# Spreading the early layer-norm squares over the attention phase and moving the first MLP pieces' preparation forward

A Trainium2 kernel in raw Bass, reviewed for correctness before it was run.

## The reference

~~~python
import numpy as np
import jax
import jax.numpy as jnp
def _softmax(x, axis=-1):
    return jax.nn.softmax(x, axis=axis)
def _gelu(x):
    return jax.nn.gelu(x, approximate=True)
def _silu(x):
    return jax.nn.silu(x)
def _sigmoid(x):
    return jax.nn.sigmoid(x)
def _layernorm(x, axis=-1, eps=1e-05):
    m = jnp.mean(x, axis=axis, keepdims=True)
    v = jnp.var(x, axis=axis, keepdims=True)
    return (x - m) / jnp.sqrt(v + eps)
def _scatter_add(tgt, idx, src, axis=0):
    return tgt.at[idx].add(src)
def _segment_sum(src, seg, n):
    return jax.ops.segment_sum(src, seg, n)
kernel_name = 'mk_xattn_ffn_d1_seqx_r8_70d7e3'
def setup_inputs(seed: int=0):
    np.random.seed(seed)
    _w = jnp.asarray
    def _rec_inputs():
        import jax
        import jax.numpy as jnp
        _rk = jax.random.key(seed)
        x = -0.0003929 + 0.9999 * jax.random.normal(jax.random.fold_in(_rk, 1), (128, 64, 128), jnp.float32)
        _lenS = 64 - jax.random.randint(jax.random.fold_in(_rk, 7), (128,), 0, max(1, 64 // 4) + 1, jnp.int32)
        _lenS2 = 64 - jax.random.randint(jax.random.fold_in(_rk, 8), (128,), 0, max(1, 64 // 4) + 1, jnp.int32)
        _ctx_1024P = jax.random.normal(jax.random.fold_in(_rk, 11), (128, 16, 128), jnp.float32)
        _ctx_1024c = jax.random.dirichlet(jax.random.fold_in(_rk, 511), 0.3 * jnp.ones((16,), jnp.float32), (128, 64))
        _ctx_1024t = jnp.einsum('bsk,bkd->bsd', _ctx_1024c, _ctx_1024P)
        _ctx_1024t = _ctx_1024t * jax.lax.rsqrt(jnp.mean(jnp.square(_ctx_1024t)) + 1e-12) * 0.953939
        ctx_1024 = 2.81802e-05 + 1.00001 * (_ctx_1024t + 0.3 * jax.random.normal(jax.random.fold_in(_rk, 611), (128, 64, 128), jnp.float32))
        return (x, ctx_1024)
    x, ctx_1024 = _rec_inputs()
    def _L0_xattn_setup():
        import jax, jax.numpy as jnp
        import numpy as np
        EPS = 1e-08
        LN_EPS = 1e-05
        def _layernorm(x, g, b):
            mu = jnp.mean(x, axis=-1, keepdims=True)
            var = jnp.var(x, axis=-1, keepdims=True)
            return (x - mu) * jax.lax.rsqrt(var + LN_EPS) * g + b
        def _prob(x):
            x = jnp.tanh(x) * 0.499 + 0.5
            return jnp.clip(x / (jnp.sum(x, axis=-1, keepdims=True) + EPS), EPS)
        key = jax.random.key(seed)
        ks = jax.random.split(key, 8)
        B, N, D = (8, 256, 128)
        H = 4 * D
        s = 0.02
        return {'q': jax.random.normal(ks[0], (B, N, D), jnp.float32), 'k': jax.random.normal(ks[1], (B, N, D), jnp.float32), 'v': jax.random.normal(ks[2], (B, N, D), jnp.float32), 'W_diff': jax.random.normal(ks[3], (D, D), jnp.float32) * s, 'b_diff': jnp.zeros((D,), jnp.float32), 'ln_g': jnp.ones((D,), jnp.float32), 'ln_b': jnp.zeros((D,), jnp.float32), 'W1': jax.random.normal(ks[4], (H, D), jnp.float32) * s, 'b1': jnp.zeros((H,), jnp.float32), 'W2': jax.random.normal(ks[5], (D, H), jnp.float32) * s, 'b2': jnp.zeros((D,), jnp.float32)}
    _L0_xattn_all = _L0_xattn_setup()
    _L0_xattn_in = {k: v for k, v in _L0_xattn_all.items() if k in ('W_diff', 'b_diff', 'ln_g', 'ln_b', 'W1', 'b1', 'W2', 'b2')}
    del _L0_xattn_all
    def _L0_ffn_setup():
        import jax, jax.numpy as jnp
        import numpy as np
        FP8_MAX = 448.0
        SCALE = 1.0
        _FP8_DTYPE = getattr(jnp, 'float8_e4m3fn', jnp.float16)
        def quantize_e4m3(t, scale):
            return jnp.clip(t / scale, -FP8_MAX, FP8_MAX).astype(_FP8_DTYPE)
        key = jax.random.key(seed)
        kx, kw = jax.random.split(key)
        B, N, C, F = (8, 512, 128, 128)
        x = jax.random.normal(kx, (B, N, C), dtype=jnp.float32)
        weight = jax.random.normal(kw, (F, C), dtype=jnp.float32) * 0.02
        bias = jnp.zeros((F,), dtype=jnp.float32)
        return {'x': x, 'weight': weight, 'bias': bias}
    _L0_ffn_all = _L0_ffn_setup()
    _L0_ffn_in = {k: v for k, v in _L0_ffn_all.items() if k in ('weight', 'bias')}
    del _L0_ffn_all
    return {'x': x, 'ctx_1024': ctx_1024, 'L0_xattn_W_diff': _L0_xattn_in['W_diff'], 'L0_xattn_b_diff': _L0_xattn_in['b_diff'], 'L0_xattn_ln_g': _L0_xattn_in['ln_g'], 'L0_xattn_ln_b': _L0_xattn_in['ln_b'], 'L0_xattn_W1': _L0_xattn_in['W1'], 'L0_xattn_b1': _L0_xattn_in['b1'], 'L0_xattn_W2': _L0_xattn_in['W2'], 'L0_xattn_b2': _L0_xattn_in['b2'], 'L0_ffn_weight': _L0_ffn_in['weight'], 'L0_ffn_bias': _L0_ffn_in['bias']}
def reference(x, ctx_1024, L0_xattn_W_diff, L0_xattn_b_diff, L0_xattn_ln_g, L0_xattn_ln_b, L0_xattn_W1, L0_xattn_b1, L0_xattn_W2, L0_xattn_b2, L0_ffn_weight, L0_ffn_bias):
    import jax
    import jax.numpy as jnp
    def _L0_xattn_ref(q, k, v, W_diff, b_diff, ln_g, ln_b, W1, b1, W2, b2):
        import jax, jax.numpy as jnp
        import numpy as np
        EPS = 1e-08
        LN_EPS = 1e-05
        def _layernorm(x, g, b):
            mu = jnp.mean(x, axis=-1, keepdims=True)
            var = jnp.var(x, axis=-1, keepdims=True)
            return (x - mu) * jax.lax.rsqrt(var + LN_EPS) * g + b
        def _prob(x):
            x = jnp.tanh(x) * 0.499 + 0.5
            return jnp.clip(x / (jnp.sum(x, axis=-1, keepdims=True) + EPS), EPS)
        D = q.shape[-1]
        q_prob = _prob(q)
        k_prob = _prob(k)
        log_ratio = jnp.log(q_prob) - jnp.log(k_prob)
        sid = jnp.einsum('bnd,bmd->bnm', q_prob - k_prob, log_ratio)
        sid_sim = -sid
        attn = jax.nn.softmax(sid_sim / D ** 0.5, axis=-1)
        attn_feat = jnp.einsum('bnm,bmd->bnd', attn, v)
        f_diff = (v - attn_feat) @ W_diff.T + b_diff + q
        h = _layernorm(f_diff, ln_g, ln_b)
        mlp = jax.nn.gelu(h @ W1.T + b1, approximate=False) @ W2.T + b2
        out = mlp + f_diff
        return _layernorm(out, ln_g, ln_b)
    def _L0_ffn_ref(x, weight, bias):
        import jax, jax.numpy as jnp
        import numpy as np
        FP8_MAX = 448.0
        SCALE = 1.0
        _FP8_DTYPE = getattr(jnp, 'float8_e4m3fn', jnp.float16)
        def quantize_e4m3(t, scale):
            return jnp.clip(t / scale, -FP8_MAX, FP8_MAX).astype(_FP8_DTYPE)
        B, N, C = x.shape
        x2d = x.reshape(B * N, C)
        x_mat = quantize_e4m3(x2d, SCALE).astype(jnp.float16)
        w_mat = quantize_e4m3(weight, SCALE).astype(jnp.float16)
        out2d = (x_mat @ w_mat.T).astype(jnp.float32) * (SCALE * SCALE)
        out2d = out2d + bias
        return out2d.reshape(B, N, -1)
    x = x + _L0_xattn_ref(_layernorm(x, axis=-1), ctx_1024, ctx_1024, L0_xattn_W_diff, L0_xattn_b_diff, L0_xattn_ln_g, L0_xattn_ln_b, L0_xattn_W1, L0_xattn_b1, L0_xattn_W2, L0_xattn_b2)
    x = x + _L0_ffn_ref(_layernorm(x, axis=-1), L0_ffn_weight, L0_ffn_bias)
    return x
_drawn_inputs = setup_inputs
def setup_inputs(seed=0):
    import zlib
    import numpy as np
    out = dict(_drawn_inputs(seed))
    spreads = {'L0_xattn_b_diff': (0.0, 0.1),
     'L0_xattn_ln_g': (1.0, 0.2),
     'L0_xattn_ln_b': (0.0, 0.1),
     'L0_xattn_b1': (0.0, 0.735),
     'L0_xattn_b2': (0.0, 0.1),
     'L0_ffn_bias': (0.0, 0.1)}
    factors = {}
    for name, (base, spread) in spreads.items():
        noise = np.random.default_rng([zlib.crc32(name.encode()), seed]).standard_normal(out[name].shape)
        drawn = base * np.exp(spread * noise) if base else spread * noise
        out[name] = jnp.asarray(drawn.astype(out[name].dtype))
    for name, factor in factors.items():
        out[name] = (out[name] * factor).astype(out[name].dtype)
    return out
~~~

## The kernel before

This version passed the check below.

Parts that the change does not touch are left out, as marked.

~~~python
from contextlib import ExitStack
import concourse.bass as bass
from concourse import mybir
F32 = mybir.dt.float32
F32R = mybir.dt.float32r
BF16 = mybir.dt.bfloat16
F16 = mybir.dt.float16
F8 = mybir.dt.float8e4
ALU = mybir.AluOpType
ACT = mybir.ActivationFunctionType
AX = mybir.AxisListType
P = 128
LN_EPS = 1e-5
PROB_EPS = 1e-8
TANH_GAIN, TANH_SHIFT = 0.499, 0.5
E4M3FN_MAX = 448.0
E4M3_SAFE = 128.0
class Piece:
    def __init__(self, n, at, g):
        self.n, self.at, self.g, self.buf, self.live = n, at, g, n % 2, True
NO_PIECE = Piece(-1, 0, 0)
NO_PIECE.live = False
def pieces_of(sizes):
    return [Piece(n, sum(sizes[:n]), g) for n, g in enumerate(sizes)]
def wait(eng, sem, count):
    if count <= 0:
        return
    eng.wait_ge(sem, count)
def is_piece(k, n):
    return k.live and k.n == n
def run_steps(pieces, last_lag, step):
    for n in range(len(pieces) + last_lag):
        step(lambda lag, n=n: pieces[n - lag] if 0 <= n - lag < len(pieces) else NO_PIECE)
def xattn_ffn_kernel(nc, x, ctx_in, W_diff, b_diff, ln_g, ln_b, W1, b1, W2, b2, Wf, bf, out):
    B, S, D = x.shape
    HID = W1.shape[0]
    HB = HID // P
    assert D == P and 2 * S == P
    T = B * S // P
    G = 4
    C = G * D
    NC = T // G
    chunks = pieces_of([G] * NC)
    pairs = pieces_of([G] * (NC - 1) + [2] * 2)
    pieces = pieces_of([G] * (NC - 1) + [2] * 2)
    NA, NP = len(pairs), len(pieces)
    EPW = 256
    x_d = x.rearrange("b s d -> (b s) d").rearrange("(t p) d -> p t d", p=P)
    ctx_d = ctx_in.rearrange("b s d -> (b s) d").rearrange("(t p) d -> p t d", p=P)
    out_d = out.rearrange("b s d -> (b s) d").rearrange("(t p) d -> p t d", p=P)
    EARLY = 2
    NORMS = NC - 2
    BF_HERE = NP - 3
    XQ_HERE = NP - 4
    XQ_ACT = NP - 3
    with ExitStack() as ctx:
        def sb(name, shape, dt=F32):
            return ctx.enter_context(nc.sbuf_tensor(name, shape, dt))
        def sem(name):
            return ctx.enter_context(nc.semaphore(name))
        bank = [ctx.enter_context(nc.psum_tensor(f"bank{i}", [P, 512], F32)) for i in range(8)]
        X = sb("X", [P, T * D])
        TQK = sb("TQK", [P, 2 * T * D])
        TQ = TQK[:, 0:T * D]
        TK = TQK[:, T * D:2 * T * D]
        F = sb("F", [P, T * D])
        PV = sb("PV", [P, T * (D + 1)])
        SUM = sb("SUM", [P, 2 * T])
        SUMQ, SUMK = SUM[:, 0:T], SUM[:, T:2 * T]
        NORM = sb("NORM", [P, 2 * T])
        RNORM = sb("RNORM", [P, 2 * T])
        GAINQ = sb("GAINQ", [P, T])
        GAINK = sb("GAINK", [P, T])
        HALFK = sb("HALFK", [P, T])
        SHIFT = sb("SHIFT", [P, T])
        NRATIO = sb("NRATIO", [P, T])
        LRATIO = sb("LRATIO", [P, T])
        VARF = NRATIO
        RSTDF = HALFK
        ident = sb("ident", [P, P])
        half_c = sb("half_c", [P, 1])
        pow_c = sb("pow_c", [P, 2 * G])
        eps_c = sb("eps_c", [P, 2 * G])
        WdT = sb("WdT", [P, D])
# ... lines 85 to 132 left out
        VT_B, P_B = (bank[0], bank[7]), (bank[1], bank[2], bank[6])
        D_B, L_B, S_B, EP_B = bank[2], bank[3], (bank[4], bank[7]), (bank[5], bank[6], bank[1])
        M1_B, M2_B, HT_B, XQ_B, FF_B = (bank[2], bank[3], bank[7]), (bank[4], bank[1]), bank[0], bank[5], bank[6]
        def last_of(at):
            return [k for k in (at(5), at(4)) if k.live and (k.n >= XQ_HERE) == (k is at(4))]
        def chunk(t, k):
            return t[:, k.at * D:(k.at + k.g) * D]
        def buf(t, k, width=C):
            return t[:, k.buf * width:k.buf * width + k.g * width // G]
        def by_act(k):
            return k.g // 2
        def by_dve(k):
            return 3 if k.g == G else k.g
        def wholes(n):
            return min(n, NC - 1)
        def tile(t, k, i):
            return t[:, k.buf * C + i * D:k.buf * C + (i + 1) * D]
        def hid(k, j):
            return hid_c[:, (k.buf * HB + j) * C:(k.buf * HB + j) * C + k.g * D]
        def m1_bank(k, j):
            return M1_B[(HB * k.n + j) % 3][:, 0:k.g * D]
        def ep_bank(k, i):
            return EP_B[(k.at + i) // 2 % 3]
        def tanh_both(k):
            return TQK[:, :].rearrange("p (s c) -> p s c", s=2)[:, :, k.at * D:(k.at + k.g) * D]
        def ln_both(k):
            return LN_c[:, :].rearrange("p (b s c) -> p b s c", b=2, s=2)[:, k.buf, :, 0:k.g * D]
        def ln_tile(side, k, i):
            at = (2 * k.buf + side) * C + i * D
            return LN_c[:, at:at + D]
        def tiles(ap):
            return ap.rearrange("p (t d) -> p t d", d=D)
        def of_tiles(t, k):
            return t[:, k.at:k.at + k.g]
        def per_tile(t, k, i):
            return t[:, k.at + i:k.at + i + 1]
        def all_tile(t, k, i, width=D):
            return t[:, (k.at + i) * width:(k.at + i + 1) * width]
        def over_tiles(row, g=G):
            return row.unsqueeze(1).broadcast_to([P, g, D])
        def over_features(col, g):
            return col.unsqueeze(2).broadcast_to([P, g, D])
        def pv_chunk(k):
            w = D + 1
            return PV[:, k.at * w:(k.at + k.g) * w].rearrange("p (t w) -> p t w", w=w)[:, :, 0:D]
        wd_in, bd_in, rows_in, w_in, wf_in, consts = (
            sem("wd_in"), sem("bd_in"), sem("rows_in"), sem("w_in"), sem("wf_in"), sem("consts"))
# ... lines 180 to 198 left out
        kpart, kpart_act, ln_ready, diff_ready, lr_ready = (
            sem("kpart"), sem("kpart_act"), sem("ln_ready"), sem("diff_ready"), sem("lr_ready"))
        qpart, diff_pool, lnq_pool, lr_pool = sem("qpart"), sem("diff_pool"), sem("lnq_pool"), sem("lr_pool")
        dT_ps, dT_sb, lT_ps, lT_sb = sem("dT_ps"), sem("dT_sb"), sem("lT_ps"), sem("lT_sb")
        s_ps, e_ready, ep_ps, rden, f_half = sem("s_ps"), sem("e_ready"), sem("ep_ps"), sem("rden"), sem("f_half")
        fvar_ready, feps_ready = sem("fvar_ready"), sem("feps_ready")
        h_ready, hT_ps, hi_ready, lo_ready = sem("h_ready"), sem("hT_ps"), sem("hi_ready"), sem("lo_ready")
        m1_ps, gelu_ready, m2_ps, o_ready = sem("m1_ps"), sem("gelu_ready"), sem("m2_ps"), sem("o_ready")
        fln_ready, frstd, ovar_ready, oeps_ready, orstd_ready = (
            sem("fln_ready"), sem("frstd"), sem("ovar_ready"), sem("oeps_ready"), sem("orstd_ready"))
        xn_ready, x1_ready, x1_bn, x1_halves, x1_terms, x1_var, x1_rstd = (
            sem("xn_ready"), sem("x1_ready"), sem("x1_bn"), sem("x1_halves"), sem("x1_terms"), sem("x1_var"),
# ... lines 211 to 216 left out
        CONSTS = 8
        W_AT = 6
        block = ctx.enter_context(nc.Block())
        @block.sync
        def _(sp):
# ... lines 222 to 244 left out
            def phase3(at):
# ... lines 246 to 248 left out
                k = at(3)
                if k.live and k.n < XQ_HERE:
                    sp.wait_ge(xq16_ready, k.n + 1)
                    wait(sp, ff_ps, k.n - 1)
# ... lines 253 to 256 left out
        def _(pool):
# ... lines 258 to 282 left out
            def phase2(at):
                k = at(0)
                if k.live:
# ... lines 286 to 288 left out
                    for i in range(by_act(k), k.g):
                        last = pool.tensor_scalar(tile(diff_c, k, i), all_tile(TK, k, i), per_tile(GAINK, k, i),
                                                  per_tile(SHIFT, k, i), ALU.mult, ALU.add)
                    last.then_inc(kpart, 1)
                    if k.g == G:
                        i = G - 1
                        pool.wait_ge(kpart, k.n + 1)
                        if is_piece(k, 0):
                            pool.wait_ge(norms, 2)
                        pool.tensor_scalar(qpart_c, all_tile(TQ, k, i), per_tile(GAINQ, k, i), None,
                                           ALU.mult).then_inc(qpart, 1)
                        pool.wait_ge(qpart, k.n + 1)
                        pool.tensor_tensor(tile(diff_c, k, i), qpart_c, tile(diff_c, k, i),
                                           ALU.add).then_inc(diff_pool, 1)
                        pool.wait_ge(ln_ready, k.n + 1)
                        if is_piece(k, 0):
                            pool.wait_ge(lratio, 1)
                        pool.tensor_scalar(ln_tile(0, k, i), ln_tile(0, k, i), per_tile(LRATIO, k, i), None,
                                           ALU.add).then_inc(lnq_pool, 1)
                        pool.wait_ge(lnq_pool, k.n + 1)
# ... lines 309 to 364 left out
            def norm_power(v):
                pool.wait_ge(fvar_ready, v.n + 1)
                two = slice(pieces[v.n // 2 * 2].at, v.at + v.g)
                cols = two.stop - two.start
                pool.tensor_tensor(VARF[:, two], VARF[:, two], eps_c[:, 0:cols], ALU.add).then_inc(feps_ready, 1)
                pool.wait_ge(feps_ready, v.n // 2)
                pool.tensor_tensor(RSTDF[:, two], VARF[:, two], pow_c[:, 0:cols], ALU.pow).then_inc(frstd, 1)
            def phase3(at):
                k = at(0)
                if k.live and k.n > 0:
                    add_b2(k)
                x1 = at(3)
                if x1.live and x1.n < XQ_ACT:
                    x1_power(x1)
                o = at(2)
                if o.live:
                    out_power(o)
                if x1.live and x1.n < XQ_ACT:
                    add_bf(x1)
                v = at(-4)
                if v.live and (v.n % 2 == 1 or v.n == NP - 1):
                    norm_power(v)
            norm_power(pieces[3])
# ... lines 388 to 400 left out
        def _(act):
# ... lines 402 to 406 left out
            def phase1(at):
                k = at(0)
                if k.live:
                    act.wait_ge(ctx_sem[k.buf], 16 * (k.n // 2 + 1))
                    for i in range(k.g):
                        last = act.activation(all_tile(TK, k, i), tile(ctx_c, k, i), ACT.Tanh,
                                              accum_out=per_tile(SUMK, k, i))
                    last.then_inc(tanh_k, 1)
                    act.wait_ge(vT_ps, k.n + 1)
                    wait(act, P_ps, k.n - 1)
                    act.activation(buf(vT_c, k), VT_B[k.buf][:, 0:k.g * D], ACT.Copy).then_inc(vT_sb, 1)
                k = at(1)
                if k.live:
                    act.wait_ge(P_ps, k.n + 1)
                    if is_piece(k, 0):
                        act.wait_ge(consts, CONSTS)
                    act.activation(pv_chunk(k), tiles(P_B[k.n % 3][:, 0:k.g * D]), ACT.Copy).then_inc(P_sb, 1)
                k = at(2)
                if k.live:
                    act.wait_ge(q_ready, k.n + 1)
                    for i in range(k.g):
                        last = act.activation(all_tile(TQ, k, i), all_tile(F, k, i), ACT.Tanh,
                                              accum_out=per_tile(SUMQ, k, i))
                    last.then_inc(tanh_q, 1)
                if is_piece(k, W_AT + 2):
                    act.wait_ge(w1u_sb, 1)
                    act.wait_ge(w_in, 16 * 5)
                    act.activation(W1h[:, :], W1u, ACT.Identity, scale=g_col[:, 0:1]).then_inc(w_sb, 1)
            run_steps(chunks, 2, phase1)
            act.preload_act_table_set("natural_log_exp_and_others")
            def upper_half(h):
                act.wait_ge(hT_ps, h.n + 1)
                wait(act, m1_ps, HB * (h.n - 1))
                act.activation(buf(hTh, h), HT_B[:, 0:h.g * D], ACT.Copy).then_inc(hi_ready, 1)
            def gelu(m, j):
                act.wait_ge(m1_ps, HB * m.n + (j + 1))
                if j == 0:
                    wait(act, m2_ps, m.n - 1)
                act.activation(hid(m, j), m1_bank(m, j), ACT.Gelu, bias=b1c[:, j:j + 1]).then_inc(gelu_ready, 1)
            def squares(k):
                act.wait_ge(f_half, (k.at + k.g) // 2)
                for i in range(k.g):
                    last = act.activation(all_tile(TK, k, i), all_tile(F, k, i), ACT.Square,
                                          scale=float(D) ** -0.5, accum_out=per_tile(VARF, k, i))
                last.then_inc(fvar_ready, 1)
            def kparts(k):
                wait(act, dT_ps, k.n - 1)
                if is_piece(k, NORMS):
                    act.wait_ge(norms, 2)
                for i in range(by_act(k)):
                    last = act.activation(tile(diff_c, k, i), all_tile(TK, k, i), ACT.Identity,
                                          bias=per_tile(SHIFT, k, i), scale=per_tile(GAINK, k, i))
                last.then_inc(kpart_act, 1)
            def phase2(at):
                k = at(0)
                if k.live:
                    wait(act, lr_ready, k.n - 1)
                    wait(act, lr_pool, wholes(k.n - 1))
                    wait(act, lT_ps, k.n - 1)
                    act.activation(ln_both(k), tanh_both(k), ACT.Ln, bias=half_c[:, 0:1],
                                   scale=TANH_GAIN).then_inc(ln_ready, 1)
                if is_piece(k, 0):
                    act.wait_ge(norms, 2)
                    act.activation(LRATIO[:, :], NRATIO[:, :], ACT.Ln).then_inc(lratio, 1)
                k = at(2)
                if k.live:
                    act.wait_ge(s_ps, k.n + 1)
                    wait(act, ep_ps, k.n - 1)
                    act.activation(buf(E_c, k, G * S), S_B[k.buf][:, 0:k.g * S], ACT.Exp,
                                   scale=-float(D) ** -0.5).then_inc(e_ready, 1)
                if is_piece(k, NA - 1):
                    act.preload_act_table_set("gelu_and_others")
                    gelu(pieces[0], 0)
                    gelu(pieces[0], 1)
                    squares(pieces[2])
                    upper_half(pieces[1])
                    gelu(pieces[0], 2)
                    squares(pieces[3])
                    gelu(pieces[0], 3)
                k = at(1)
                if k.live:
                    wait(act, s_ps, k.n - 1)
                    act.wait_ge(dT_ps, k.n + 1)
                    act.activation(buf(dT_c, k), D_B[:, 0:k.g * D], ACT.Copy).then_inc(dT_sb, 1)
                    act.wait_ge(lT_ps, k.n + 1)
                    act.activation(buf(lT_c, k), L_B[:, 0:k.g * D], ACT.Copy).then_inc(lT_sb, 1)
                k = at(-1)
                if k.live:
                    kparts(k)
                k = at(0)
                if k.n >= NA - 2 and k.live:
                    first = pieces[k.n - (NA - 2)]
                    squares(first)
                    act.wait_ge(fvar_ready, first.n + 1)
                    act.activation(of_tiles(VARF, first), of_tiles(VARF, first), ACT.Ln,
                                   bias=eps_c[:, 0:1]).then_inc(fln_ready, 1)
                    act.wait_ge(fln_ready, first.n + 1)
                    act.activation(of_tiles(RSTDF, first), of_tiles(VARF, first), ACT.Exp,
                                   scale=-0.5).then_inc(frstd, 1)
                if is_piece(at(2), NA - 2):
                    upper_half(pieces[0])
            act.wait_ge(w_done, 1)
            act.wait_ge(b1_ready, 1)
            act.wait_ge(sel_ready, 1)
            act.wait_ge(norms, 1)
            kparts(pairs[0])
            run_steps(pairs, 2, phase2)
            def rounded(q):
                act.wait_ge(ff_ps, q.n + 1)
                wait(act, y_ready, q.n - 1)
                act.activation(buf(r16_c, q), FF_B[:, 0:q.g * D], ACT.Copy).then_inc(r16_ready, 1)
            def out_squares(o):
                act.wait_ge(o_ready, o.n + 1)
                wait(act, oeps_ready, o.n - 1)
                for i in range(o.g):
                    last = act.activation(all_tile(TK, o, i), all_tile(F, o, i), ACT.Square,
                                          scale=float(D) ** -0.5,
                                          accum_out=sso[:, o.buf * G + i:o.buf * G + i + 1])
                last.then_inc(ovar_ready, 1)
            def phase3(at):
                h, m, o, c = at(0), at(1), at(2), at(3)
                if m.live and m.n > 0:
                    gelu(m, 0)
                    gelu(m, 1)
                if is_piece(m, 1):
                    act.wait_ge(wf_ps, 1)
                    act.activation(WfT[:, :], XQ_B[:, 0:D], ACT.Copy).then_inc(wf_sb, 1)
                if h.live and h.n > 1:
                    upper_half(h)
                q = at(5)
                if q.live and q.n < XQ_HERE:
                    rounded(q)
                if o.live and not is_piece(m, NP - 1):
                    out_squares(o)
                if m.live and m.n > 0:
                    gelu(m, 2)
                    gelu(m, 3)
# ... lines 544 to 546 left out
                if v.live:
                    squares(v)
                if c.live and c.n < XQ_HERE:
                    act.wait_ge(xq_ready, c.n + 1)
                    if c.n > 1:
# ... lines 552 to 554 left out
            def quantise(q):
                act.wait_ge(nmr_ready, q.n - XQ_ACT + 1)
                wait(act, xqT_ps, q.n - 1 - XQ_HERE)
                for i in range(q.g):
                    at_i = q.buf * G + i
                    last = act.activation(tile(xq_c, q, i), all_tile(F, q, i), ACT.Identity,
                                          bias=nmr[:, at_i:at_i + 1], scale=xrstd[:, at_i:at_i + 1],
                                          saturate=False)
                last.then_inc(xq_act, 1)
# ... lines 564 to 581 left out
        def _(dve):
            def centre_row(row, steps_before):
# ... lines 584 to 587 left out
                dve.wait_ge(row_step, n + 2)
                return dve.tensor_scalar(row, row, row_mean[:, :], None, ALU.subtract)
            def split_row(row, hl, steps_before):
                n = steps_before
                dve.tensor_copy(hl, row).then_inc(hl_step, 1)
                dve.wait_ge(hl_step, n + 1)
                low = hl[S:P, :]
                return dve.tensor_tensor(low, row[S:P, :], low.bitcast(F32), ALU.subtract)
            dve.memset(sel_raw, 0.0).then_inc(sel_step, 1)
            dve.wait_ge(sel_step, 1)
# ... lines 598 to 619 left out
            def stats_var(k, terms, done):
                mv = xmv[:, k.buf * G * 2:(k.buf * G + k.g) * 2].rearrange("p (t s) -> p t s", s=2)
                dve.wait_ge(terms, k.n + 1)
                dve.tensor_tensor(buf(xvar, k, G), buf(xgap, k, G), mv[:, :, 1], ALU.add).then_inc(done, 1)
            def take_norms(first, end, part):
                cols, n = slice(first * G, end * G), 2 * part
                sums, norm, rnorm = (t[:, :].rearrange("p (s t) -> p s t", s=2)[:, :, cols] for t in (SUM, NORM, RNORM))
                dve.wait_ge(tanh_k, end)
# ... lines 628 to 641 left out
            def phase1(at):
                s, q, r = at(0), at(1), at(3)
                if s.live:
                    dve.wait_ge(x_in[s.buf], 16 * (s.n // 2 + 1))
                    for i in range(s.g):
                        last = dve.bn_stats(xstat[:, (s.buf * G + i) * 6:(s.buf * G + i + 1) * 6], all_tile(X, s, i))
                    last.then_inc(x_bn, 1)
                if r.live:
# ... lines 650 to 655 left out
                if is_piece(r, W_AT + 1):
                    dve.tensor_copy(W2T[:, :], bank[4][:, :]).then_inc(wt_sb, 1)
                if is_piece(q, NC - 1):
                    dve.wait_ge(w_sb, 1)
                    dve.scalar_tensor_tensor(out=W1l[:, :], in0=bank[3][:, :], scalar=g_col[:, 0:1],
# ... lines 661 to 667 left out
                if q.live:
                    dve.wait_ge(x_rstd, q.n + 1)
                    for i in range(q.g):
                        m = (q.buf * G + i) * 2
                        last = dve.tensor_scalar(all_tile(F, q, i), all_tile(X, q, i), xmv[:, m:m + 1],
                                                 xrstd[:, q.buf * G + i:q.buf * G + i + 1], ALU.subtract, ALU.mult)
                    last.then_inc(q_ready, 1)
                if is_piece(r, NORMS - 1):
                    take_norms(0, NORMS, 0)
                    dve.wait_ge(b1_ps, 1)
                    dve.tensor_tensor(b1c[:, :], bank[5][:, 0:HB], b1_raw[:, :], ALU.add).then_inc(b1_ready, 1)
            run_steps(chunks, 3, phase1)
            take_norms(NORMS, NC, 1)
            def take_h(h):
                wait(dve, hT_ps, h.n - 1)
                dve.tensor_tensor(tiles(h_c[h.buf][:, 0:h.g * D]), tiles(chunk(F, h)), over_features(of_tiles(RSTDF, h), h.g),
                                  ALU.mult).then_inc(h_ready, 1)
            def lower_half(h):
                dve.wait_ge(hi_ready, h.n + 1)
                dve.tensor_tensor(buf(hTl, h), HT_B[:, 0:h.g * D], buf(hTh, h).bitcast(F32),
                                  ALU.subtract).then_inc(lo_ready, 1)
            def phase2(at):
                k = at(0)
                if k.live:
                    dve.wait_ge(kpart_act, k.n + 1)
                    dve.wait_ge(kpart, k.n + 1)
                    for i in range(by_dve(k)):
                        last = dve.scalar_tensor_tensor(out=tile(diff_c, k, i), in0=all_tile(TQ, k, i),
                                                        scalar=per_tile(GAINQ, k, i),
                                                        in1=tile(diff_c, k, i), op0=ALU.mult, op1=ALU.add)
                    last.then_inc(diff_ready, 1)
                    dve.wait_ge(ln_ready, k.n + 1)
                    if is_piece(k, 0):
                        dve.wait_ge(lratio, 1)
                    for i in range(by_dve(k)):
                        last = dve.scalar_tensor_tensor(out=ln_tile(1, k, i), in0=ln_tile(0, k, i),
                                                        scalar=per_tile(LRATIO, k, i), in1=ln_tile(1, k, i),
                                                        op0=ALU.add, op1=ALU.subtract)
                    last.then_inc(lr_ready, 1)
                if is_piece(k, NA - 1):
                    dve.wait_ge(frstd, 1)
                    take_h(pieces[0])
                k = at(2)
                if is_piece(k, NA - 2):
                    lower_half(pieces[0])
                if k.live:
                    dve.wait_ge(ep_ps, k.n + 1)
                    for i in range(0, k.g, 2):
                        o = k.buf * G + i
                        last = dve.reciprocal(nrden[:, o:o + 2],
                                              ep_bank(k, i)[:, :].rearrange("p (t w) -> p t w", w=EPW)[:, :, D])
                    last.then_inc(rden, 1)
                    dve.wait_ge(rden, k.n + 1)
                    for i in range(k.g):
                        ep = ep_bank(k, i)[:, (i % 2) * EPW:(i % 2) * EPW + D]
                        last = dve.scalar_tensor_tensor(out=all_tile(F, k, i), in0=ep,
                                                        scalar=nrden[:, k.buf * G + i:k.buf * G + i + 1],
                                                        in1=all_tile(F, k, i), op0=ALU.mult, op1=ALU.add)
                        if i % 2 == 1:
                            last.then_inc(f_half, 1)
                if is_piece(k, NA - 2):
                    dve.wait_ge(frstd, 2)
                    dve.wait_ge(dT_ps, NA - 1)
                    take_h(pieces[1])
                if is_piece(k, NA - 1):
                    lower_half(pieces[1])
            dve.wait_ge(rows_in, 16 * 3)
            centre_row(b2_r, 2).then_inc(rows_ready, 1)
            dve.wait_ge(pq_ready, NC)
            run_steps(pairs, 2, phase2)
            def output(o):
                dve.wait_ge(m2_ps, o.n + 1)
                dve.wait_ge(b2_added[o.n % 3], 16 * (o.n // 3 + 1))
                dve.tensor_tensor(chunk(F, o), M2_B[o.buf][:, 0:o.g * D], chunk(F, o), ALU.add).then_inc(o_ready, 1)
            def residual(x1):
                dve.wait_ge(orstd_ready, x1.n + 1)
                for i in range(x1.g):
                    last = dve.scalar_tensor_tensor(out=all_tile(F, x1, i), in0=all_tile(F, x1, i),
                                                    scalar=orstd[:, x1.buf * G + i:x1.buf * G + i + 1],
                                                    in1=g_r, op0=ALU.mult, op1=ALU.mult)
                last.then_inc(xn_ready, 1)
                dve.wait_ge(xn_ready, x1.n + 1)
                dve.tensor_tensor(chunk(F, x1), chunk(X, x1), chunk(F, x1), ALU.add).then_inc(x1_ready, 1)
            def x1_moments(x1):
                dve.wait_ge(x1_ready, x1.n + 1)
                for i in range(x1.g):
                    at_i = x1.buf * G + i
                    last = dve.bn_stats(xstat[:, at_i * 6:at_i * 6 + 6], all_tile(F, x1, i))
                last.then_inc(x1_bn, 1)
            def quantise(q):
                wait(dve, xq16_ready, min(q.n - 1, XQ_HERE))
                wait(dve, xqT_ps, q.n - 1 - XQ_HERE)
                dve.wait_ge(x1_rstd, q.n + 1)
                for i in range(q.g):
                    m = (q.buf * G + i) * 2
                    last = dve.tensor_scalar(tile(xq_c, q, i), all_tile(F, q, i), xmv[:, m:m + 1],
                                             xrstd[:, q.buf * G + i:q.buf * G + i + 1],
                                             ALU.subtract, ALU.mult, saturate=False)
# ... lines 766 to 780 left out
            def phase3(at):
                h, o, x1, y = at(0), at(2), at(3), at(5)
                if h.live:
                    if h.n >= EARLY:
                        dve.wait_ge(frstd, EARLY + h.n // 2)
                    if h.n > 1:
                        take_h(h)
                if o.live:
                    output(o)
                if x1.live:
                    residual(x1)
                    x1_stats(x1)
                if h.live and h.n > 1:
                    lower_half(h)
                if y.live:
                    result(y)
                if x1.live and x1.n < XQ_ACT:
                    quantise(x1)
            dve.wait_ge(xb_ready, NC)
            run_steps(pieces, 1, phase3)
            full, early, last = pieces[NP - 3], pieces[NP - 2], pieces[NP - 1]
# ... lines 802 to 811 left out
        def _(pe):
# ... lines 813 to 850 left out
            for j in range(HB):
                last = pe.matmul(bank[5][:, j:j + 1], W1u[:, j * D:(j + 1) * D], b_col[:, :], start=True, stop=True)
            last.then_inc(b1_ps, 1)
            def turn_h(h):
                pe.wait_ge(h_ready, h.n + 1)
                wait(pe, lo_ready, h.n)
                wait(pe, hi_ready, h.n)
                for i in range(h.g):
                    last = pe.transpose(HT_B[:, i * D:(i + 1) * D], h_c[h.buf][:, i * D:(i + 1) * D], ident[:, :])
                last.then_inc(hT_ps, 1)
            def mlp1(m, j):
                if j == 0:
                    pe.wait_ge(hi_ready, m.n + 1)
                    pe.wait_ge(lo_ready, m.n + 1)
                wait(pe, gelu_ready, HB * m.n + (j - 2))
                ps = m1_bank(m, j)
                w_hi, w_lo = W1h[:, j * P:(j + 1) * P], W1l[:, j * P:(j + 1) * P]
                pe.matmul(ps, w_hi, buf(hTh, m), start=True, stop=False)
                pe.matmul(ps, w_hi, buf(hTl, m), start=False, stop=False)
                pe.matmul(ps, w_lo, buf(hTh, m), start=False, stop=True).then_inc(m1_ps, 1)
            def mlp2(m, j):
                if j == 0:
                    wait(pe, o_ready, m.n - 1)
                pe.wait_ge(gelu_ready, HB * m.n + (j + 1))
                for i in range(m.g):
                    last = pe.matmul(M2_B[m.buf][:, i * D:(i + 1) * D], hid(m, j)[:, i * D:(i + 1) * D],
                                     W2T[:, j * D:(j + 1) * D], start=(j == 0 and i == 0), stop=(j == HB - 1),
                                     skip_group_check=True)
                if j == HB - 1:
                    last.then_inc(m2_ps, 1)
            def phase2(at):
                k = at(2)
                if is_piece(k, NA - 2):
                    turn_h(pieces[0])
                if k.live:
                    pe.wait_ge(e_ready, k.n + 1)
                    for i in range(k.g):
                        o = (i % 2) * EPW
                        if i % 2 == 0:
                            wait(pe, f_half, (k.at + i) // 2 - 2)
                        for b in range(2):
                            rows_b = slice(b * S, (b + 1) * S)
                            last = pe.matmul(ep_bank(k, i)[rows_b, o:o + D + 1],
                                             buf(E_c, k, G * S)[rows_b, i * S:(i + 1) * S],
                                             all_tile(PV, k, i, D + 1)[rows_b, :], start=True, stop=True)
                    last.then_inc(ep_ps, 1)
                if is_piece(k, NA - 1):
                    mlp1(pieces[0], 2)
                    turn_h(pieces[1])
                k = at(1)
                if k.live:
                    pe.wait_ge(dT_sb, k.n + 1)
                    pe.wait_ge(lT_sb, k.n + 1)
                    wait(pe, e_ready, k.n - 1)
                    for i in range(k.g):
                        for b in range(2):
                            rows_b = slice(b * S, (b + 1) * S)
                            last = pe.matmul(S_B[k.buf][rows_b, i * S:(i + 1) * S], tile(lT_c, k, i)[:, rows_b],
                                             tile(dT_c, k, i)[:, rows_b], start=True, stop=True)
                    last.then_inc(s_ps, 1)
                if is_piece(k, NA - 1):
                    mlp1(pieces[0], 0)
                    mlp1(pieces[0], 1)
                k = at(0)
                if k.live:
                    pe.wait_ge(diff_ready, k.n + 1)
                    pe.wait_ge(diff_pool, wholes(k.n + 1))
                    wait(pe, dT_sb, k.n)
                    for i in range(k.g):
# ... lines 920 to 926 left out
                    last.then_inc(lT_ps, 1)
            pe.wait_ge(pq_ready, NC)
            pe.wait_ge(w_done, 1)
            run_steps(pairs, 2, phase2)
            def phase3(at):
                h, m, q = at(0), at(1), at(4)
                if m.live and m.n > 0:
                    mlp1(m, 0)
                    mlp1(m, 1)
                if h.live and h.n > 1:
                    turn_h(h)
                if is_piece(m, 1):
                    pe.wait_ge(f_half, T // 2)
                    pe.wait_ge(wf_q, 1)
                    pe.transpose(XQ_B[:, 0:D], wq[1], ident[:, :]).then_inc(wf_ps, 1)
                if is_piece(q, 0):
                    pe.wait_ge(wf_sb, 1)
                if m.live:
# ... lines 945 to 950 left out
                    mlp2(m, 3)
                if q.live and q.n >= XQ_HERE:
                    if q.n < XQ_ACT:
                        pe.wait_ge(xq_ready, q.n + 1)
# ... lines 955 to 960 left out
                    last.then_inc(xqT_ps, 1)
                if q.live and q.n < XQ_HERE:
                    pe.wait_ge(xqT_in[q.buf], 16 * (q.n // 2 + 1))
                if q.live and q.n >= XQ_HERE:
                    pe.wait_ge(xqT_sb, q.n - XQ_HERE + 1)
                if q.live:
# ... lines 967 to 972 left out
_INS = ['x', 'ctx_1024', 'L0_xattn_W_diff', 'L0_xattn_b_diff', 'L0_xattn_ln_g', 'L0_xattn_ln_b', 'L0_xattn_W1',
        'L0_xattn_b1', 'L0_xattn_W2', 'L0_xattn_b2', 'L0_ffn_weight', 'L0_ffn_bias']
def kernel(**inputs):
# ... lines 976 to 981 left out
    for name in _INS:
        a = _np.ascontiguousarray(inputs[name])
        arrays[f"in_{name}_dram"] = a
        args.append(nc.dram_tensor(f"in_{name}_dram", a.shape, _mybir.dt.from_np(a.dtype), kind="ExternalInput").ap())
    shape = arrays["in_x_dram"].shape
    args.append(nc.dram_tensor("out_0_dram", shape, _mybir.dt.float32, kind="ExternalOutput").ap())
    xattn_ffn_kernel(nc, *args)
    r = _run(nc, [arrays], core_ids=[0])
    return r.results[0]["out_0_dram"]
~~~

## The change

The sums of squares for the first two pieces were computed in bursts at the end of the attention phase, where they held up the scalar engine. The change issues one tile's `Square` per step from pair 6 onward, in the slack between the two PSUM evacuations. It then takes one `Ln` over all eight columns and two `Exp` for the reciprocal deviations. With `frstd` ready sooner, the vector engine takes `h` for piece 0 one step earlier, and its transpose, upper half and lower half each move one step earlier too.

~~~diff
--- before.py
+++ after.py
@@ -48,8 +48,9 @@
     x_d = x.rearrange("b s d -> (b s) d").rearrange("(t p) d -> p t d", p=P)
     ctx_d = ctx_in.rearrange("b s d -> (b s) d").rearrange("(t p) d -> p t d", p=P)
     out_d = out.rearrange("b s d -> (b s) d").rearrange("(t p) d -> p t d", p=P)
     EARLY = 2
+    SQUARES_AT = 6
     NORMS = NC - 2
     BF_HERE = NP - 3
     XQ_HERE = NP - 4
     XQ_ACT = NP - 3
@@ -442,13 +443,15 @@
                 act.wait_ge(m1_ps, HB * m.n + (j + 1))
                 if j == 0:
                     wait(act, m2_ps, m.n - 1)
                 act.activation(hid(m, j), m1_bank(m, j), ACT.Gelu, bias=b1c[:, j:j + 1]).then_inc(gelu_ready, 1)
+            def square(k, i):
+                return act.activation(all_tile(TK, k, i), all_tile(F, k, i), ACT.Square,
+                                      scale=float(D) ** -0.5, accum_out=per_tile(VARF, k, i))
             def squares(k):
                 act.wait_ge(f_half, (k.at + k.g) // 2)
                 for i in range(k.g):
-                    last = act.activation(all_tile(TK, k, i), all_tile(F, k, i), ACT.Square,
-                                          scale=float(D) ** -0.5, accum_out=per_tile(VARF, k, i))
+                    last = square(k, i)
                 last.then_inc(fvar_ready, 1)
             def kparts(k):
                 wait(act, dT_ps, k.n - 1)
                 if is_piece(k, NORMS):
@@ -487,24 +490,29 @@
                 if k.live:
                     wait(act, s_ps, k.n - 1)
                     act.wait_ge(dT_ps, k.n + 1)
                     act.activation(buf(dT_c, k), D_B[:, 0:k.g * D], ACT.Copy).then_inc(dT_sb, 1)
+                    nth = k.n - SQUARES_AT
+                    if 0 <= nth < EARLY * G:
+                        first = pieces[nth // G]
+                        act.wait_ge(f_half, (first.at + first.g) // 2)
+                        last = square(first, nth % G)
+                        if nth % G == G - 1:
+                            last.then_inc(fvar_ready, 1)
                     act.wait_ge(lT_ps, k.n + 1)
                     act.activation(buf(lT_c, k), L_B[:, 0:k.g * D], ACT.Copy).then_inc(lT_sb, 1)
                 k = at(-1)
                 if k.live:
                     kparts(k)
-                k = at(0)
-                if k.n >= NA - 2 and k.live:
-                    first = pieces[k.n - (NA - 2)]
-                    squares(first)
-                    act.wait_ge(fvar_ready, first.n + 1)
-                    act.activation(of_tiles(VARF, first), of_tiles(VARF, first), ACT.Ln,
+                if is_piece(k, SQUARES_AT + EARLY * G):
+                    act.wait_ge(fvar_ready, EARLY)
+                    act.activation(VARF[:, 0:EARLY * G], VARF[:, 0:EARLY * G], ACT.Ln,
                                    bias=eps_c[:, 0:1]).then_inc(fln_ready, 1)
-                    act.wait_ge(fln_ready, first.n + 1)
-                    act.activation(of_tiles(RSTDF, first), of_tiles(VARF, first), ACT.Exp,
-                                   scale=-0.5).then_inc(frstd, 1)
-                if is_piece(at(2), NA - 2):
+                    act.wait_ge(fln_ready, 1)
+                    for first in pieces[0:EARLY]:
+                        act.activation(of_tiles(RSTDF, first), of_tiles(VARF, first), ACT.Exp,
+                                       scale=-0.5).then_inc(frstd, 1)
+                if is_piece(at(2), NA - 3):
                     upper_half(pieces[0])
             act.wait_ge(w_done, 1)
             act.wait_ge(b1_ready, 1)
             act.wait_ge(sel_ready, 1)
@@ -703,14 +711,13 @@
                         last = dve.scalar_tensor_tensor(out=ln_tile(1, k, i), in0=ln_tile(0, k, i),
                                                         scalar=per_tile(LRATIO, k, i), in1=ln_tile(1, k, i),
                                                         op0=ALU.add, op1=ALU.subtract)
                     last.then_inc(lr_ready, 1)
-                if is_piece(k, NA - 1):
+                if is_piece(k, NA - 2):
                     dve.wait_ge(frstd, 1)
+                    dve.wait_ge(diff_pool, NC - 1)
                     take_h(pieces[0])
                 k = at(2)
-                if is_piece(k, NA - 2):
-                    lower_half(pieces[0])
                 if k.live:
                     dve.wait_ge(ep_ps, k.n + 1)
                     for i in range(0, k.g, 2):
                         o = k.buf * G + i
@@ -724,8 +731,10 @@
                                                         scalar=nrden[:, k.buf * G + i:k.buf * G + i + 1],
                                                         in1=all_tile(F, k, i), op0=ALU.mult, op1=ALU.add)
                         if i % 2 == 1:
                             last.then_inc(f_half, 1)
+                if is_piece(k, NA - 3):
+                    lower_half(pieces[0])
                 if is_piece(k, NA - 2):
                     dve.wait_ge(frstd, 2)
                     dve.wait_ge(dT_ps, NA - 1)
                     take_h(pieces[1])
@@ -879,9 +888,9 @@
                 if j == HB - 1:
                     last.then_inc(m2_ps, 1)
             def phase2(at):
                 k = at(2)
-                if is_piece(k, NA - 2):
+                if is_piece(k, NA - 3):
                     turn_h(pieces[0])
                 if k.live:
                     pe.wait_ge(e_ready, k.n + 1)
                     for i in range(k.g):
~~~

## The check

The check is the build for the chip, then a run in the instruction-level simulator with its race detector on. The run must end, and the outputs must be finite and agree with the reference within bounds. The ways it can end:

A. it passes
B. a data race: two accesses to the same memory (SBUF, PSUM or DRAM) that nothing orders, a PSUM bank conflict among them
C. a semaphore race: a wait that different increments can meet, or an increment or clear that is not ordered with a wait and can change what the wait sees
D. deadlock or hang: instructions wait on each other for ever, whether the build finds the cycle, the simulator stops, or the run times out
E. NaN or inf turns up in an output or on the way
F. wrong values: finite, but they differ from the reference by more than the check allows
G. a read of memory that was never written or still holds another tile's data, or an access out of bounds
H. the build refuses the kernel: no space, an operand or instruction that the hardware rules do not allow, or a check of the builder such as low-precision accumulation
I. the chip stops the program with an error

## The review, before the run

Sizes: T = 64, G = 4, NC = 16, NA = NP = 17, EARLY = 2, SQUARES_AT = 6. `run_steps(pairs, 2, phase2)` runs n = 0..18, and `at(lag)` is `pairs[n - lag]`, so `at(-1)` is `pairs[n + 1]`.

**`fvar_ready` on the scalar engine (highest risk).** The new squares sit in the `k = at(1)` block with `nth = k.n - SQUARES_AT`.
- They run for k.n = 6..13, which is steps n = 7..14.
- The increment is under `if nth % G == G - 1`. It fires at nth = 3 (k.n = 9, step 10) and nth = 7 (k.n = 13, step 14).

The consumer is `if is_piece(k, SQUARES_AT + EARLY * G): act.wait_ge(fvar_ready, EARLY)`, that is k.n == 14 and a wait for 2. The question is which `k` this is. The old code reassigned `k = at(0)` just before its block, and that line is removed. The last assignment is now `k = at(-1)`, made for `kparts(k)`. So k.n == 14 holds at n + 1 = 14, which is step 13.

At step 13 the `at(1)` block holds pair 12, so nth = 6. That is tile 2 of piece 1, with no increment, and `fvar_ready` stands at 1. The second increment belongs to the tile 3 square, which the same engine issues in step 14, behind the wait. The ScalarE queue is strict FIFO, so nothing later on that engine can pass the wait.

Every visible increment of `fvar_ready` is on ACT: this block and `squares`, whose next call is in step 18. The pool only waits on it, in `norm_power`. No other engine can release the wait.

The rest of the machine then stops:
- PE in step 14 waits `dT_sb` and `lT_sb` at 14, and ACT has given 13.
- DVE in step 14 passes `kpart_act` at 15, because `kparts(pairs[14])` was issued before the wait. It then stops at `ln_ready` 15, since ACT's step 14 `Ln` never issues.

With `at(0)` the block would run at step 14, after nth = 7, and the count would be right.

**Accesses made before that point.**
- F: `act.wait_ge(f_half, (first.at + first.g) // 2)` asks 2 for piece 0 and 4 for piece 1. DVE gives two increments per full piece, so both are met long before steps 7 and 11.
- TK: the square overwrites tiles that ACT's `Ln`, `kparts` and the pool's gain product read. The pool read reaches ACT through `kpart`, `diff_ready` and `dT_ps`. Safe.
- VARF aliases NRATIO. Its last visible reader is the `LRATIO` activation in ACT's step 0; `lratio`, the DVE work and `f_half` come back to ACT before step 7. Safe.

**Later moves, if they were reached.**
- `dve.wait_ge(diff_pool, NC - 1)` asks 15, and the pool gives one per full piece (0..14), so the count fits.
- `frstd` still gets two increments from ACT before the pool's, and `fln_ready` gets one for a wait of 1.
- `turn_h`, `upper_half` and `lower_half` all move to `at(2) == NA - 3`, step 16, after `take_h` in step 15. They stay mutually consistent.
- HT_B is bank 0, whose phase 1 use as VT_B is finished.
- The aliases of `h_c` and `hTh` are in lines left out. A race there is possible, but those accesses come after the stop at step 13.

**Numerics and build.** Operands and shapes are the same kind as before. `VARF[:, 0:EARLY * G]` is eight columns, exactly the tiles of pieces 0 and 1. `eps_c[:, 0:1]` is used as before.

The place that deserves the least trust is the `is_piece(k, SQUARES_AT + EARLY * G)` test, which inherits `k = at(-1)`. ACT waits there for its own later increment.

A 2%, B 2%, C 1%, D 93%, E 0.5%, F 0.5%, G 0.5%, H 0.5%, I 0%.

Forecast: D

## The result

The version deadlocked.

~~~text
DeadlockException: Deadlock detected!
simulate(): machine quiescent with 21 timeline(s) still parked — deadlock:
  core 0 I-1200: parked on SemWait { wait: SyncWait { sync_type: semaphore, id: 173, ant_name: Some("fvar_ready"), wait_mode: sem_ge_imm, wait_value: Some(2), wait_reg: None }, receive_overhead_ns: 8 }
  core 0 I-1202: parked on DeviceAcquire { device: Engine { engine: Activation, component: WAIT_STAGE }, role: OTHER, parts: DeviceParts { mask: 65535, mode: 0 } }
  core 0 I-1203: parked on DeviceAcquire { device: Engine { engine: Activation, component: WAIT_STAGE }, role: OTHER, parts: DeviceParts { mask: 65535, mode: 0 } }
  core 0 I-1206: parked on DeviceAcquire { device: Engine { engine: Activation, component: WAIT_STAGE }, role: OTHER, parts: DeviceParts { mask: 65535, mode: 0 } }
  core 0 I-137: parked on SemWait { wait: SyncWait { sync_type: semaphore, id: 203, ant_name: Some("xq16_ready"), wait_mode: sem_ge_imm, wait_value: Some(1), wait_reg: None }, receive_overhead_ns: 0 }
  core 0 I-2391: parked on SemWait { wait: SyncWait { sync_type: semaphore, id: 157, ant_name: Some("ln_ready"), wait_mode: sem_ge_imm, wait_value: Some(15), wait_reg: None }, receive_overhead_ns: 7 }
  core 0 I-2392: parked on DeviceAcquire { device: Engine { engine: DVE, component: WAIT_STAGE }, role: OTHER, parts: DeviceParts { mask: 65535, mode: 0 } }
  core 0 I-2393: parked on DeviceAcquire { device: Engine { engine: DVE, component: WAIT_STAGE }, role: OTHER, parts: DeviceParts { mask: 65535, mode: 0 } }
  core 0 I-2395: parked on DeviceAcquire { device: Engine { engine: DVE, component: WAIT_STAGE }, role: OTHER, parts: DeviceParts { mask: 65535, mode: 0 } }
  core 0 I-2396: parked on DeviceAcquire { device: Engine { engine: DVE, component: WAIT_STAGE }, role: OTHER, parts: DeviceParts { mask: 65535, mode: 0 } }
  core 0 I-2398: parked on DeviceAcquire { device: Engine { engine: DVE, component: WAIT_STAGE }, role: OTHER, parts: DeviceParts { mask: 65535, mode: 0 } }
  core 0 I-2399: parked on DeviceAcquire { device: Engine { engine: DVE, component: WAIT_STAGE }, role: OTHER, parts: DeviceParts { mask: 65535, mode: 0 } }
  core 0 I-2400: parked on DeviceAcquire { device: Engine { engine: DVE, component: WAIT_STAGE }, role: OTHER, parts: DeviceParts { mask: 65535, mode: 0 } }
  core 0 I-2401: parked on DeviceAcquire { device: Engine { engine: DVE, component: WAIT_STAGE }, role: OTHER, parts: DeviceParts { mask: 65535, mode: 0 } }
[cut]
~~~

## The repair

A later version passed the same check. Against the failing version:

~~~diff
--- before.py
+++ after.py
@@ -497,19 +497,19 @@
                         act.wait_ge(f_half, (first.at + first.g) // 2)
                         last = square(first, nth % G)
                         if nth % G == G - 1:
                             last.then_inc(fvar_ready, 1)
                     act.wait_ge(lT_ps, k.n + 1)
                     act.activation(buf(lT_c, k), L_B[:, 0:k.g * D], ACT.Copy).then_inc(lT_sb, 1)
                 k = at(-1)
                 if k.live:
                     kparts(k)
-                if is_piece(k, SQUARES_AT + EARLY * G):
+                if is_piece(at(1), SQUARES_AT + EARLY * G):
                     act.wait_ge(fvar_ready, EARLY)
                     act.activation(VARF[:, 0:EARLY * G], VARF[:, 0:EARLY * G], ACT.Ln,
                                    bias=eps_c[:, 0:1]).then_inc(fln_ready, 1)
                     act.wait_ge(fln_ready, 1)
                     for first in pieces[0:EARLY]:
                         act.activation(of_tiles(RSTDF, first), of_tiles(VARF, first), ACT.Exp,
                                        scale=-0.5).then_inc(frstd, 1)
                 if is_piece(at(2), NA - 3):
                     upper_half(pieces[0])
~~~

## Why

**The fault.** The new block is guarded by `if is_piece(k, SQUARES_AT + EARLY * G):`, which tests for 14. In the version before, a line `k = at(0)` stood in front of the block it replaces. The change removed that line, so the name `k` still holds the value from `k = at(-1)`, assigned a few lines above for `kparts(k)`. The wait must come after the squares, but the two places now count with different lags:

- The squares run in the `k = at(1)` block with `nth = k.n - SQUARES_AT`.
- The wait on them is placed by `at(-1)`, two steps earlier for the same number.

**The arithmetic.** In `run_steps`, `at(lag)` is piece n - lag of step n.

- The increment under `if nth % G == G - 1` fires at nth = 3 and nth = 7. Those are pairs 9 and 13 at `at(1)`, so steps 10 and 14.
- The guard is true when n + 1 = 14, so in step 13.
- `act.wait_ge(fvar_ready, EARLY)` asks for 2, but by then only one increment has been issued.

**The order.** The waiter is the scalar engine's wait in step 13. The holder is its own `last.then_inc(fvar_ready, 1)` in step 14, which stands later in the same instruction stream. The other visible increments, in `squares`, are also on this engine and come in step 18 or later. The engine therefore waits for an instruction queued behind the wait.

**The message.** The parked wait on `fvar_ready` with value 2 fits this line. The only other visible waits on that semaphore are the pool's in `norm_power`, which first asks for 4. Instructions I-1202, I-1203 and I-1206 are parked on the Activation engine's `WAIT_STAGE`.

The vector engine's wait on `ln_ready` for 15 fixes the step. It is the wait `k.n + 1` for pair 14 at `at(0)`, so step 14. The scalar engine issued its `Ln` in steps 0 to 13, which is 14 increments, and the fifteenth lies behind the blocked wait. The wait on `xq16_ready` for 1 belongs to piece 0 of `phase3` on the sync engine, which depends on work that is never reached.

**The repair.** One line changes: the guard becomes `is_piece(at(1), SQUARES_AT + EARLY * G)`. It is now true in step 15, after the second increment was issued in step 14. It also names its lag, so it no longer depends on the last assignment to `k`. This cures the cause, because the wait follows both increments in program order. The other lines of that diff are context.

The rest of the first change is kept as it was: the spread squares, the earlier `take_h`, and the earlier transpose and halves. The repaired version passed, so none of them causes the deadlock by itself or fails this check.

**Not settled.** Putting `k = at(0)` back would place the block in step 14, after nth = 7, and satisfy the count. That was not run. The list of parked instructions is cut, so the tensor and pool engines' stopping points are not shown.

## On a chip

It would hang on a chip too: the Trainium skill, page "PSUM — Partial Sum Buffer", gives ScalarE a strict FIFO queue, so the increment cannot overtake the wait in front of it. The page "Debugging Trainium Hangs" names unsatisfiable semaphore waits as a cause of hangs. No chip run is shown.

## The review in hindsight

The review was right. The deciding step was asking which `k` the guard reads once `k = at(0)` is gone, then counting: "At step 13 the `at(1)` block holds pair 12, so nth = 6." It also predicted the vector engine's stop at `ln_ready` 15, and the message shows that wait.

One side statement is wrong: "PE in step 14 waits `dT_sb` and `lT_sb` at 14, and ACT has given 13." The counts are right, but the tensor engine meets another wait first. Its `phase2` begins with `at(2)`, which in step 14 is pair 12, and asks `pe.wait_ge(e_ready, k.n + 1)`, that is 13. The scalar engine's `Exp` in step 13 was for pair 11, so `e_ready` stands at 12. By the visible code the tensor engine stops there. The printed part of the message does not show its stop, and the forecast does not rest on it.

## What to carry to other kernels

When a change removes or moves an assignment to a reused name such as `k`, look up which assignment each later test now reads, and write down the step in which that test is true. For a wait on an engine's own increments, list the steps of both and check that every counted increment is issued before the wait, since an in-order queue cannot supply it afterwards. In a software-pipelined loop, a guard that follows work done at one lag is easier to check when it names that same lag, as the repaired line does with `at(1)`.
